# A change to a kernel

A Trainium2 kernel in Tile for eight cores. Each change is traced through the code before it is run; then its result is given, and at the end why.

## The inputs

From the reference program:

~~~python
kernel_name = 'mk_macaron_d1_jaxref_r8_2745a8'
_drawn_inputs = setup_float32
def setup_float32(seed: int=0):
    np.random.seed(seed)
    _w = jnp.asarray
    def _L0_attn_setup():
        import jax, jax.numpy as jnp
        import numpy as np
        import math
        HIDDEN = 256
        NUM_HEADS = 16
        HEAD_SIZE = HIDDEN // NUM_HEADS
        BATCH = 2
        SEQ = 256
        key = jax.random.key(0)
        k_x, k_wq, k_bq, k_wo, k_bo = jax.random.split(key, 5)
        scale_in = 1.0 / math.sqrt(HIDDEN)
        return {'x': jax.random.normal(k_x, (BATCH, SEQ, HIDDEN), dtype=jnp.float32), 'Wqkv': jax.random.normal(k_wq, (HIDDEN, 3 * HIDDEN), dtype=jnp.float32) * scale_in, 'bqkv': jax.random.normal(k_bq, (3 * HIDDEN,), dtype=jnp.float32) * 0.01, 'Wo': jax.random.normal(k_wo, (HIDDEN, HIDDEN), dtype=jnp.float32) * scale_in, 'bo': jax.random.normal(k_bo, (HIDDEN,), dtype=jnp.float32) * 0.01}
    _L0_attn_in = _L0_attn_setup()
    def _L0_ffn_setup():
        import jax, jax.numpy as jnp
        import numpy as np
        HIDDEN = 256
        N_EXPERTS = 8
        N_SHARED = 2
        TOP_K = 2
        MOE_FF = 176
        SHARED_FF = N_SHARED * MOE_FF
        SCALE = 2.5
        BATCH, SEQ = (2, 128)
        key = jax.random.key(0)
        ks = jax.random.split(key, 8)
        s = 0.02
        return {'hidden_states': jax.random.normal(ks[0], (BATCH, SEQ, HIDDEN), jnp.float32), 'gate_w': jax.random.normal(ks[1], (N_EXPERTS, HIDDEN), jnp.float32) * s, 'shared_wg': jax.random.normal(ks[2], (SHARED_FF, HIDDEN), jnp.float32) * s, 'shared_wu': jax.random.normal(ks[3], (SHARED_FF, HIDDEN), jnp.float32) * s, 'shared_wd': jax.random.normal(ks[4], (HIDDEN, SHARED_FF), jnp.float32) * s, 'exp_wg': jax.random.normal(ks[5], (N_EXPERTS, MOE_FF, HIDDEN), jnp.float32) * s, 'exp_wu': jax.random.normal(ks[6], (N_EXPERTS, MOE_FF, HIDDEN), jnp.float32) * s, 'exp_wd': jax.random.normal(ks[7], (N_EXPERTS, HIDDEN, MOE_FF), jnp.float32) * s}
    _L0_ffn_in = _L0_ffn_setup()
    _d = {'L0_attn_x': _L0_attn_in['x'], 'L0_attn_Wqkv': _L0_attn_in['Wqkv'], 'L0_attn_bqkv': _L0_attn_in['bqkv'], 'L0_attn_Wo': _L0_attn_in['Wo'], 'L0_attn_bo': _L0_attn_in['bo'], 'L0_ffn_gate_w': _L0_ffn_in['gate_w'], 'L0_ffn_shared_wg': _L0_ffn_in['shared_wg'], 'L0_ffn_shared_wu': _L0_ffn_in['shared_wu'], 'L0_ffn_shared_wd': _L0_ffn_in['shared_wd'], 'L0_ffn_exp_wg': _L0_ffn_in['exp_wg'], 'L0_ffn_exp_wu': _L0_ffn_in['exp_wu'], 'L0_ffn_exp_wd': _L0_ffn_in['exp_wd']}
    _x0 = _d['L0_attn_x']
    _d['L0_attn_x'] = jax.random.normal(jax.random.fold_in(jax.random.key(0), 1), (4, 512, 256), dtype=_x0.dtype)
    del _x0
    return _d
def setup_float32(seed=0):
    import zlib
    import numpy as np
    out = dict(_drawn_inputs(seed))
    spreads = {}
    factors = {'L0_attn_bqkv': 4.878,
     'L0_attn_bo': 5.872,
     'L0_ffn_gate_w': 8.569,
     'L0_ffn_shared_wg': 2.893,
     'L0_ffn_shared_wu': 2.862,
     'L0_ffn_shared_wd': 2.857,
     'L0_ffn_exp_wg': 2.721,
     'L0_ffn_exp_wu': 2.692,
     'L0_ffn_exp_wd': 2.679}
    for name, (base, spread) in spreads.items():
        noise = np.random.default_rng([zlib.crc32(name.encode()), seed]).standard_normal(out[name].shape)
        drawn = base * np.exp(spread * noise) if base else spread * noise
        out[name] = jnp.asarray(drawn.astype(out[name].dtype))
    for name, factor in factors.items():
        out[name] = (out[name] * factor).astype(out[name].dtype)
    return out
def setup_inputs():
    return {k: jnp.asarray(v).astype(jnp.bfloat16) for k, v in setup_float32(0).items()}
~~~

## The kernel

This version passes the check below. Lines that stand in the diff are not repeated here, as marked.

~~~python
import numpy as np
import ml_dtypes
import concourse.bass as bass
import concourse.tile as tile
from concourse import mybir
from concourse.kernels.custom_comms.operand import DstId, remote_transfer
from concourse.libnrt import (
    PhysicalAddress,
    get_dma_mask_from_physical,
    logical_to_physical_core_id,
)
from concourse.masks import make_identity
F32 = mybir.dt.float32
BF = mybir.dt.bfloat16
ALU = mybir.AluOpType
ACT = mybir.ActivationFunctionType
AX = mybir.AxisListType
PSUM = bass.MemoryType.PSUM
LNEXP = "natural_log_exp_and_others"
NODE = 128
FF = 1408
FFT = 1760
NCH = 14
def input_shard_spec():
    return {"L0_attn_x": (("core_a", "core_b"), None, None)}
def _target(arm, rank):
    lg = arm.logical - arm.logical % 8 + rank
    ph = logical_to_physical_core_id(lg, arm.node_id_4, trn_type="TRN2")
    src = arm.pa.phys
    return PhysicalAddress.from_phys(ph), get_dma_mask_from_physical(src, ph)
def kernel(tc: tile.TileContext, ins: dict, outs: list) -> None:
    nc = tc.nc
    v, s, g, t, sy = nc.vector, nc.scalar, nc.gpsimd, nc.tensor, nc.sync
# ... lines 34 to 45 stand in the diff
        tc.tile_pool(name="big", bufs=1) as bp,
# ... lines 47 to 88 stand in the diff
        idb = cp.tile([128, 128], BF, name="idb")
# ... lines 90 to 190 stand in the diff
                v.max(out=m8[:], in_=sc[:])
                den = wk.tile([128, 1], F32, name="den")
# ... lines 193 to 265 stand in the diff
            g.tensor_copy(
# ... lines 267 to 300 stand in the diff
            for arm in tc.SwitchCoreId([mybir.EngineType.Pool], n=4 * NODE):
                pa, mk = _target(arm, (arm.logical % 8) ^ 1)
                assert mk == 0xFFFF, mk
                cc.remote_dma(
                    xTp[:], xT2[:], remote_sem=cc.sems[0], pid=pa.pnc, routing_id=pa.rid, dma_engine_mask=mk
# ... lines 306 to 428 stand in the diff
~~~

## The check

Each version is built for the chip and then run in the instruction-level simulator with its race detector on. The run must end, and the outputs must be finite and agree with the reference within bounds. A version can fail by a data race, a semaphore race, a deadlock, NaN or inf, wrong values, a read of memory that it has not written, or a refusal by the build. The simulator fills memory that was never written with NaN and refuses most reads of bytes that still belong to an earlier tile. Tile gives a tile its slot at its first write; tiles of one tag take their slots in the order in which the code first writes them, while other ready work may be reordered; a deadlock over slots is found when the kernel is built.

## Change 1, to the kernel above

~~~diff
--- before.py
+++ after.py
@@ -34,12 +34,11 @@
     out = outs[0]
     x_in = ins["L0_attn_x"]
     jreg = sy.partition_id() % 2
-    tri = np.tril(np.ones((128, 128), np.float32))
-    m = np.zeros((2, 128, 512), np.float32)
+    u = np.arange(64)
+    m = np.zeros((2, 128, 64), np.float32)
     for j in range(2):
-        m[j, :, 256:384] = np.where(tri > 0, 0, -40000.0)
-        pm = tri if j == 1 else np.tril(np.ones((128, 128)), -1)
-        m[j, :, 384:512] = np.where(pm > 0, 0, -40000.0)
+        m[j, 0:64] = u[:, None] <= u[None, :]
+        m[j, 64:128] = (u[:, None] <= u[None, :]) if j == 1 else (u[:, None] < u[None, :])
     mask_d = nc.inline_tensor(m.astype(ml_dtypes.bfloat16), name="maskc")
     with (
         tc.tile_pool(name="const", bufs=1) as cp,
@@ -47,42 +46,42 @@
         tc.tile_pool(name="work", bufs=3) as wk,
         tc.tile_pool(name="ps", bufs=1, space=PSUM) as ps,
     ):
+        def a_tile(dt=F32):
+            return ps.tile([128, 2, 512 if dt == F32 else 1024], dt, name="psa", tag="A", bufs=3)
+        def o_tile(dt=F32):
+            return ps.tile([128, 512 if dt == F32 else 1024], dt, name="pso", tag="O", bufs=2)
+        s.preload_act_table_set(LNEXP)
+        gw = cp.tile([8, 256], BF, name="gw")
+        s.dma_start(out=gw[:], in_=ins["L0_ffn_gate_w"][:, :])
         x0 = bp.tile([128, 2, 256], BF, name="x0")
         sy.dma_start(
             out=x0[:],
             in_=x_in[0].rearrange("(k p j) d -> j p k d", k=2, p=128)[bass.ds(jreg, 1)],
         )
-        gw = cp.tile([8, 256], BF, name="gw")
-        s.dma_start(out=gw[:], in_=ins["L0_ffn_gate_w"][:, :])
-        wnat = {}
-        for nm, eng in (("wg", sy), ("wu", s)):
-            w_ = bp.tile([128, NCH, 256], BF, name=nm + "n")
-            wnat[nm] = w_
-            eng.dma_start(
-                out=w_[:, 0:11, :],
-                in_=ins["L0_ffn_exp_" + nm].rearrange("e f d -> (e f) d").rearrange("(c p) d -> p c d", p=128),
-            )
-            eng.dma_start(
-                out=w_[:, 11:13, :],
-                in_=ins["L0_ffn_shared_" + nm][0:256, :].rearrange("(c p) d -> p c d", p=128),
-            )
-            eng.dma_start(out=w_[0:96, 13, :], in_=ins["L0_ffn_shared_" + nm][256:352, :])
-        wdn = bp.tile([128, 2, FFT], BF, name="wdn")
-        for k in range(2):
-            (sy, s)[k].dma_start(
-                out=wdn[:, k, 0:FF].rearrange("p (e f) -> p e f", e=8),
-                in_=ins["L0_ffn_exp_wd"][:, k * 128 : (k + 1) * 128, :].rearrange("e p f -> p e f"),
-            )
-        sy.dma_start(out=wdn[:, :, FF:], in_=ins["L0_ffn_shared_wd"].rearrange("(k p) f -> p k f", p=128))
+        wS, wE = {}, {}
+        for nm in ("wg", "wu"):
+            wS[nm] = bp.tile([128, 2, 384], BF, name=nm + "S")
+            wE[nm] = bp.tile([128, 2, FF], BF, name=nm + "E")
+            g.memset(wS[nm][:, :, 352:], 0.0)
+        for nm in ("wg", "wu"):
+            sy.dma_start_transpose(out=wS[nm][:, :, 0:352], in_=ins["L0_ffn_shared_" + nm][:, :])
+        for nm in ("wg", "wu"):
+            sy.dma_start_transpose(
+                out=wE[nm][:], in_=ins["L0_ffn_exp_" + nm].rearrange("e f d -> (e f) d")
+            )
+        wdn = bp.tile([128, 8, 2, 176], BF, name="wdn")
+        s.dma_start(out=wdn[:], in_=ins["L0_ffn_exp_wd"].rearrange("e (p r) f -> p e (r f)", r=2))
+        sdn = bp.tile([128, 2, 352], BF, name="sdn")
+        s.dma_start(out=sdn[:], in_=ins["L0_ffn_shared_wd"].rearrange("(p r) f -> p r f", r=2))
         wqkv = bp.tile([128, 2, 768], BF, name="wqkv")
         s.dma_start(out=wqkv[:], in_=ins["L0_attn_Wqkv"].rearrange("(k p) f -> p k f", p=128))
         wo = bp.tile([128, 2, 256], BF, name="wo")
-        sy.dma_start(out=wo[:], in_=ins["L0_attn_Wo"].rearrange("(k p) f -> p k f", p=128))
+        g.dma_start(out=wo[:], in_=ins["L0_attn_Wo"].rearrange("(k p) f -> p k f", p=128))
         brow = cp.tile([1, 768], BF, name="brow")
-        s.dma_start(out=brow[:], in_=ins["L0_attn_bqkv"].rearrange("(o f) -> o f", o=1))
+        g.dma_start(out=brow[:], in_=ins["L0_attn_bqkv"].rearrange("(o f) -> o f", o=1))
         bo = cp.tile([1, 256], BF, name="bo")
-        sy.dma_start(out=bo[:], in_=ins["L0_attn_bo"].rearrange("(o f) -> o f", o=1))
-        mask = cp.tile([128, 512], BF, name="mask")
+        g.dma_start(out=bo[:], in_=ins["L0_attn_bo"].rearrange("(o f) -> o f", o=1))
+        mask = cp.tile([128, 64], BF, name="mask")
         sy.dma_start(out=mask[:], in_=mask_d[bass.ds(jreg, 1)].rearrange("o p f -> (o p) f"))
         idf = cp.tile([128, 128], F32, name="idf")
         make_identity(nc, idf[:])
@@ -90,101 +89,42 @@
         v.tensor_copy(out=idb[:], in_=idf[:])
         epsb = cp.tile([128, 1], F32, name="epsb")
         v.memset(epsb[:], 1e-5)
-        ones = cp.tile([1, 128], BF, name="ones")
+        ones = cp.tile([128, 128], BF, name="ones")
         v.memset(ones[:], 1.0)
-        s.preload_act_table_set(LNEXP)
-        def tr_tile(dt=BF):
-            return ps.tile([128, 1024 if dt == BF else 512], dt, name="trp", tag="tr", bufs=2)
-        def mm_tile():
-            return ps.tile([128, 512], F32, name="mmp", tag="mm", bufs=4)
-        def acc_tile():
-            return ps.tile([128, 512], F32, name="accp", tag="acc", bufs=2)
-        evn = [0]
-        def evac(dst, src):
-            evn[0] += 1
-            if evn[0] % 2:
-                v.tensor_copy(out=dst, in_=src)
-            else:
-                s.copy(out=dst, in_=src)
         gwT = cp.tile([128, 2, 8], F32, name="gwT")
-        p = tr_tile()
+        p = o_tile(BF)
         for k in range(2):
             t.transpose(p[:, k * 8 : k * 8 + 8], gw[:, k * 128 : (k + 1) * 128], idb[0:8, 0:8])
         v.tensor_copy(out=gwT[:], in_=p[:, 0:16].rearrange("p (k e) -> p k e", k=2))
-        wT = {}
-        def prep_gu():
-            for nm in ("wg", "wu"):
-                wT[nm] = bp.tile([128, 2, NCH * 128], BF, name=nm + "T")
+        def ln_block(x, b, xn):
+            st = wk.tile([128, 6], F32, name="st")
+            mv = wk.tile([128, 2], F32, name="mv")
+            rs = wk.tile([128, 1], F32, name="rs")
+            v.bn_stats(out=st[:], in_=x[:, b, :])
+            v.bn_aggr(out=mv[:], in_=st[:])
+            s.activation(out=rs[:], in_=mv[:, 1:2], func=ACT.Ln, bias=epsb[:])
+            s.activation(out=rs[:], in_=rs[:], func=ACT.Exp, scale=-0.5)
+            v.tensor_scalar(
+                out=xn[:], in0=x[:, b, :], scalar1=mv[:, 0:1], scalar2=rs[:], op0=ALU.subtract, op1=ALU.mult
+            )
+        def ln_router(x, nm):
+            xT = bp.tile([128, 2, 256], BF, name="xT" + nm)
+            wb = bp.tile([128, 2, 256], BF, name="wb" + nm)
+            for b in range(2):
+                xn = wk.tile([128, 256], F32, name="xn")
+                ln_block(x, b, xn)
+                p = o_tile()
                 for k in range(2):
-                    for c0 in range(0, NCH, 7):
-                        p = tr_tile()
-                        for c in range(c0, c0 + 7):
-                            r = 96 if c == 13 else 128
-                            t.transpose(
-                                p[:, (c - c0) * 128 : (c - c0) * 128 + r],
-                                wnat[nm][0:r, c, k * 128 : (k + 1) * 128],
-                                idb[0:r, 0:r],
-                            )
-                        n = 7 * 128 - (32 if c0 == 7 else 0)
-                        evac(wT[nm][:, k, c0 * 128 : c0 * 128 + n], p[:, 0:n])
-        def prep_d():
-            wT["wd"] = bp.tile([128, NCH, 256], BF, name="wdT")
-            for c0 in range(0, NCH, 4):
-                cs = range(c0, min(c0 + 4, NCH))
-                p = tr_tile()
-                for c in cs:
-                    r = 96 if c == 13 else 128
-                    for k in range(2):
-                        t.transpose(
-                            p[0:r, (c - c0) * 256 + k * 128 : (c - c0) * 256 + (k + 1) * 128],
-                            wdn[:, k, c * 128 : c * 128 + r],
-                            idb[:],
-                        )
-                n = len(cs) - (c0 == 12)
-                evac(wT["wd"][:, c0 : c0 + n, :], p[:, 0 : n * 256].rearrange("p (c d) -> p c d", d=256))
-                if c0 == 12:
-                    evac(wT["wd"][0:96, 13, :], p[0:96, 256:512])
-        def ln(x, nm):
-            xn = bp.tile([128, 2, 256], F32, name="xn" + nm)
-            for k in range(2):
-                st = wk.tile([128, 6], F32, name="st")
-                mv = wk.tile([128, 2], F32, name="mv")
-                rs = wk.tile([128, 1], F32, name="rs")
-                v.bn_stats(out=st[:], in_=x[:, k, :])
-                v.bn_aggr(out=mv[:], in_=st[:])
-                s.activation(out=rs[:], in_=mv[:, 1:2], func=ACT.Ln, bias=epsb[:])
-                s.activation(out=rs[:], in_=rs[:], func=ACT.Exp, scale=-0.5)
-                v.tensor_scalar(
-                    out=xn[:, k, :], in0=x[:, k, :], scalar1=mv[:, 0:1], scalar2=rs[:], op0=ALU.subtract, op1=ALU.mult
-                )
-            p = tr_tile(F32)
-            for k in range(2):
-                for b in range(2):
-                    t.transpose(
-                        p[:, k * 256 + b * 128 : k * 256 + (b + 1) * 128],
-                        xn[:, b, k * 128 : (k + 1) * 128],
-                        idf[:],
-                    )
-            pv = p[:].rearrange("p (k f) -> p k f", k=2)
-            xT = bp.tile([128, 2, 256], BF, name="xT" + nm)
-            v.tensor_copy(out=xT[:], in_=pv)
-            return xT, pv
-        def router(pv, nm):
-            x32 = bp.tile([128, 2, 256], F32, name="x32" + nm)
-            s.copy(out=x32[:], in_=pv)
-            ws = []
-            for b in range(2):
-                p = mm_tile()
+                    t.transpose(p[:, k * 128 : (k + 1) * 128], xn[:, k * 128 : (k + 1) * 128], idf[:])
+                pv = p[:, 0:256].rearrange("p (k f) -> p k f", k=2)
+                x32 = wk.tile([128, 2, 128], F32, name="x32")
+                s.copy(out=x32[:], in_=pv)
+                v.tensor_copy(out=xT[:, :, b * 128 : (b + 1) * 128], in_=pv)
+                pl = o_tile()
                 for k in range(2):
-                    t.matmul(
-                        p[:, 0:8],
-                        lhsT=x32[:, k, b * 128 : (b + 1) * 128],
-                        rhs=gwT[:, k, :],
-                        start=(k == 0),
-                        stop=(k == 1),
-                    )
+                    t.matmul(pl[:, 0:8], lhsT=x32[:, k, :], rhs=gwT[:, k, :], start=(k == 0), stop=(k == 1))
                 sc = wk.tile([128, 8], F32, name="sc")
-                s.activation(out=sc[:], in_=p[:, 0:8], func=ACT.Exp, scale=-1.0)
+                s.activation(out=sc[:], in_=pl[:, 0:8], func=ACT.Exp, scale=-1.0)
                 v.tensor_scalar(out=sc[:], in0=sc[:], scalar1=1.0, scalar2=None, op0=ALU.add)
                 v.reciprocal(out=sc[:], in_=sc[:])
                 m8 = wk.tile([128, 8], F32, name="m8")
@@ -193,73 +133,99 @@
                 v.tensor_tensor(out=den[:], in0=m8[:, 0:1], in1=m8[:, 1:2], op=ALU.add)
                 v.tensor_scalar(out=den[:], in0=den[:], scalar1=1e-20, scalar2=0.8, op0=ALU.add, op1=ALU.mult)
                 v.reciprocal(out=den[:], in_=den[:])
-                w = bp.tile([128, 8], F32, name=f"w{nm}{b}")
+                w = wk.tile([128, 8], F32, name="w")
                 v.scalar_tensor_tensor(
                     out=w[:], in0=sc[:], scalar=m8[:, 1:2], in1=sc[:], op0=ALU.is_ge, op1=ALU.mult
                 )
-                v.tensor_scalar(out=w[:], in0=w[:], scalar1=den[:], scalar2=None, op0=ALU.mult)
-                ws.append(w)
-            return ws
-        def ffn(x, xT, ws, xo, nm):
-            for b in range(2):
-                h = bp.tile([128, FFT], BF, name=f"h{nm}{b}")
-                for gi in range(5):
-                    pg, pu = mm_tile(), mm_tile()
-                    for pp, wn in ((pg, "wg"), (pu, "wu")):
+                w16 = wk.tile([128, 8, 16], BF, name="w16")
+                v.tensor_scalar(
+                    out=w16[:],
+                    in0=w[:].unsqueeze(2).broadcast_to((128, 8, 16)),
+                    scalar1=den[:],
+                    scalar2=None,
+                    op0=ALU.mult,
+                )
+                pw = o_tile(BF)
+                t.transpose(pw[:, 0:128], w16[:].rearrange("p e i -> p (e i)"), idb[:])
+                v.tensor_copy(
+                    out=wb[:, :, b * 128 : (b + 1) * 128], in_=pw[:, 0:128].unsqueeze(1).broadcast_to((128, 2, 128))
+                )
+            return xT, wb
+        wd = {}
+        def prep_d():
+            wd["t"] = bp.tile([128, NCH, 256], BF, name="wdT")
+            g.memset(wd["t"][96:128, 2, :], 0.0)
+            wdr = bp.tile([128, 2, FF], BF, name="wdr")
+            for r in range(2):
+                v.tensor_copy(out=wdr[:, r, :].rearrange("p (e f) -> p e f", e=8), in_=wdn[:, :, r, :])
+            for c0 in (0, 3, 7, 11):
+                cs = range(c0, {0: 3, 3: 7, 7: 11, 11: 14}[c0])
+                p = o_tile(BF)
+                for c in cs:
+                    for r in range(2):
+                        o = ((c - c0) * 2 + r) * 128
+                        if c < 3:
+                            n = min(128, 352 - c * 128)
+                            src = sdn[:, r, c * 128 : c * 128 + n]
+                        else:
+                            n = 128
+                            src = wdr[:, r, c - 3 : FF : 11]
+                        t.transpose(p[0:n, o : o + 128], src, idb[:])
+                for c in ([0, 1], [2]) if c0 == 0 else (list(cs),):
+                    n = 96 if c == [2] else 128
+                    src = p[0:n, (c[0] - c0) * 256 : (c[-1] + 1 - c0) * 256].rearrange(
+                        "p (c r d) -> p c r d", r=2, d=128
+                    )
+                    dst = wd["t"][0:n, c[0] : c[-1] + 1, :].rearrange("p c (d r) -> p c r d", r=2)
+                    if c0 == 0:
+                        v.tensor_scalar(out=dst, in0=src, scalar1=0.5, scalar2=None, op0=ALU.mult)
+                    elif c0 == 7:
+                        s.copy(out=dst, in_=src)
+                    else:
+                        v.tensor_copy(out=dst, in_=src)
+        def w_chunk(nm, c, k):
+            if c < 3:
+                return wS[nm][:, k, c * 128 : (c + 1) * 128]
+            return wE[nm][:, k, c - 3 : FF : 11]
+        def ffn(x, xT, wb, xo, nm):
+            hs = []
+            for pr in range(7):
+                P = a_tile()
+                for i in range(2):
+                    for gu, wn in ((0, "wg"), (1, "wu")):
                         for k in range(2):
                             t.matmul(
-                                pp[:, 0:352],
-                                lhsT=xT[:, k, b * 128 : (b + 1) * 128],
-                                rhs=wT[wn][:, k, gi * 352 : (gi + 1) * 352],
+                                P[:, gu, i * 256 : (i + 1) * 256],
+                                lhsT=w_chunk(wn, 2 * pr + i, k),
+                                rhs=xT[:, k, :],
                                 start=(k == 0),
                                 stop=(k == 1),
                             )
-                    sg = wk.tile([128, 352], BF, name="sg")
-                    s.activation(out=sg[:], in_=pg[:, 0:352], func=ACT.Silu)
-                    if gi < 4:
-                        for e in range(2):
-                            sl = slice(e * 176, (e + 1) * 176)
-                            v.scalar_tensor_tensor(
-                                out=h[:, gi * 352 + e * 176 : gi * 352 + (e + 1) * 176],
-                                in0=pu[:, sl],
-                                scalar=ws[b][:, 2 * gi + e : 2 * gi + e + 1],
-                                in1=sg[:, sl],
-                                op0=ALU.mult,
-                                op1=ALU.mult,
-                            )
-                    else:
-                        v.scalar_tensor_tensor(
-                            out=h[:, 1408:], in0=pu[:, 0:352], scalar=0.5, in1=sg[:], op0=ALU.mult, op1=ALU.mult
-                        )
-                hT = bp.tile([128, NCH, 128], BF, name=f"hT{nm}{b}")
-                for c0 in range(0, NCH, 7):
-                    p = tr_tile()
-                    for c in range(c0, c0 + 7):
-                        r = 96 if c == 13 else 128
-                        t.transpose(
-                            p[0:r, (c - c0) * 128 : (c - c0 + 1) * 128], h[:, c * 128 : c * 128 + r], idb[:]
-                        )
-                    n = 7 - (c0 == 7)
-                    evac(hT[:, c0 : c0 + n, :], p[:, 0 : n * 128].rearrange("p (c d) -> p c d", d=128))
-                    if c0 == 7:
-                        evac(hT[0:96, 13, :], p[0:96, 768:896])
-                po = acc_tile()
+                sg = wk.tile([128, 2, 256], BF, name="sg")
+                s.activation(out=sg[:].rearrange("p i f -> p (i f)"), in_=P[:, 0, :], func=ACT.Silu)
+                if pr >= 1:
+                    i0 = 1 if pr == 1 else 0
+                    v.tensor_tensor(out=sg[:, i0:, :], in0=sg[:, i0:, :], in1=wb[:, i0:, :], op=ALU.mult)
+                h = bp.tile([128, 512], BF, name=f"h{pr}", tag=f"h{pr}")
+                v.tensor_tensor(out=h[:], in0=P[:, 1, :], in1=sg[:].rearrange("p i f -> p (i f)"), op=ALU.mult)
+                hs.append(h)
+            for b in range(2):
+                po = o_tile()
                 for c in range(NCH):
-                    r = 96 if c == 13 else 128
+                    o = (c % 2) * 256 + b * 128
                     t.matmul(
                         po[:, 0:256],
-                        lhsT=hT[0:r, c, :],
-                        rhs=wT["wd"][0:r, c, :],
+                        lhsT=hs[c // 2][:, o : o + 128],
+                        rhs=wd["t"][:, c, :],
                         start=(c == 0),
                         stop=(c == NCH - 1),
                     )
                 v.tensor_tensor(out=xo[:, b, :], in0=po[:, 0:256], in1=x[:, b, :], op=ALU.add)
-        xT1, pv1 = ln(x0, "a")
-        ws1 = router(pv1, "a")
-        prep_gu()
+        xT1, wb1 = ln_router(x0, "a")
         prep_d()
         x1 = bp.tile([128, 2, 256], F32, name="x1")
-        ffn(x0, xT1, ws1, x1, "a")
+        ffn(x0, xT1, wb1, x1, "a")
+        s.preload_act_table_set(LNEXP)
         qw = bp.tile([128, 2, 2, 16, 32], BF, name="qw")
         g.memset(qw[:], 0.0)
         for qk in range(2):
@@ -267,34 +233,56 @@
                 out=qw[:, :, qk, :, 0:16],
                 in_=wqkv[:, :, qk * 256 : (qk + 1) * 256].rearrange("p k (h n) -> p k h n", h=16),
             )
+        wop = bp.tile([128, 4, 256], BF, name="wop")
+        g.memset(wop[:], 0.0)
+        for j in range(4):
+            g.dma_start(
+                out=wop[32 * j : 32 * j + 16, :, :],
+                in_=ins["L0_attn_Wo"].rearrange("(c j i) d -> j i c d", j=4, i=16)[j],
+            )
+        Vp = bp.tile([128, 4, 16, 32], BF, name="Vp")
+        g.memset(Vp[:], 0.0)
         bpad = cp.tile([1, 2, 16, 32], BF, name="bpad")
         g.memset(bpad[:], 0.0)
         g.tensor_copy(out=bpad[:, :, :, 0:16], in_=brow[:, 0:512].rearrange("o (q h n) -> o q h n", q=2, h=16))
-        pb = mm_tile()
+        pb = o_tile()
         bpv = bpad[:].rearrange("o q h n -> o (q h n)")
         for c in range(8):
             t.matmul(pb[:, c : c + 1], lhsT=bpv[:, c * 128 : (c + 1) * 128], rhs=ones[0:1, 0:1], start=True, stop=True)
-        bcol = cp.tile([128, 8], F32, name="bcol")
-        v.tensor_copy(out=bcol[:], in_=pb[:, 0:8])
-        pb2 = mm_tile()
         for c in range(2):
             t.matmul(
-                pb2[:, c : c + 1],
+                pb[:, 8 + c : 9 + c],
                 lhsT=brow[:, 512 + c * 128 : 512 + (c + 1) * 128],
                 rhs=ones[0:1, 0:1],
                 start=True,
                 stop=True,
             )
+        bcol = cp.tile([128, 8], F32, name="bcol")
+        v.tensor_copy(out=bcol[:], in_=pb[:, 0:8])
         bvc = cp.tile([128, 2], BF, name="bvc")
-        v.tensor_copy(out=bvc[:], in_=pb2[:, 0:2])
-        pb3 = acc_tile()
+        v.tensor_copy(out=bvc[:], in_=pb[:, 8:10])
+        pb3 = o_tile()
         for c in range(2):
-            t.matmul(pb3[0:1, 0:256], lhsT=bvc[:, c : c + 1], rhs=wo[:, c, :], start=(c == 0), stop=False)
-        t.matmul(pb3[0:1, 0:256], lhsT=ones[0:1, 0:1], rhs=bo[:], start=False, stop=True)
-        bof = cp.tile([1, 2, 256], BF, name="bof")
-        v.tensor_copy(out=bof[:, 0, :], in_=pb3[0:1, 0:256])
-        v.tensor_tensor(out=bof[:, 1, :], in0=pb3[0:1, 0:256], in1=bof[:, 0, :], op=ALU.subtract)
-        xT2, _ = ln(x1, "b")
+            t.matmul(
+                pb3[:, 0:256],
+                lhsT=bvc[:, c : c + 1].broadcast_to((128, 128)),
+                rhs=wo[:, c, :],
+                start=(c == 0),
+                stop=False,
+            )
+        t.matmul(pb3[:, 0:256], lhsT=ones[0:1, :], rhs=bo[:], start=False, stop=True)
+        bob = cp.tile([128, 256], F32, name="bob")
+        v.tensor_copy(out=bob[:], in_=pb3[:, 0:256])
+        xT2 = bp.tile([128, 2, 256], BF, name="xTb")
+        for b in range(2):
+            xn = wk.tile([128, 256], BF, name="xnb")
+            ln_block(x1, b, xn)
+            p = o_tile(BF)
+            for k in range(2):
+                t.transpose(p[:, k * 128 : (k + 1) * 128], xn[:, k * 128 : (k + 1) * 128], idb[:])
+            v.tensor_copy(
+                out=xT2[:, :, b * 128 : (b + 1) * 128], in_=p[:, 0:256].rearrange("p (k f) -> p k f", k=2)
+            )
         xTp = bp.tile([128, 2, 256], BF, name="xTp")
         with tc.collective(replica_groups=[list(range(8))], shared_outs=[xTp[:]], sems=2) as cc:
             passed = cc.remote_sem_update_broadcast(cc.sems[1]).ins
@@ -306,123 +294,154 @@
                 )
             cc.wait_inc(cc.sems[0], 16, acquire=[xTp[:]])
             cc.wait_inc(cc.sems[1], passed.remote_sem_inc(), acquire=[xTp[:]])
+        g.tensor_tensor(
+            out=x1[:], in0=x1[:], in1=bob[:].unsqueeze(1).broadcast_to((128, 2, 256)), op=ALU.add
+        )
         qT = bp.tile([128, 4, 256], BF, name="qT")
-        kT = bp.tile([128, 4, 512], BF, name="kT")
-        V = bp.tile([128, 4, 256], BF, name="V")
+        kT = bp.tile([128, 4, 4, 2, 64], BF, name="kT")
         qwv = qw[:].rearrange("p k q h n -> p k q (h n)")
-        for c in range(4):
-            p = mm_tile()
-            for k in range(2):
-                t.matmul(
-                    p[:, 0:256], lhsT=qwv[:, k, 0, c * 128 : (c + 1) * 128], rhs=xT2[:, k, :], start=(k == 0), stop=(k == 1)
-                )
-            v.tensor_scalar(out=qT[:, c, :], in0=p[:, 0:256], scalar1=bcol[:, c : c + 1], scalar2=None, op0=ALU.add)
-        for src, o in ((xT2, 0), (xTp, 1)):
+        def proj(qk, src):
+            p = a_tile()
             for c in range(4):
-                p = mm_tile()
                 for k in range(2):
                     t.matmul(
-                        p[:, 0:256],
-                        lhsT=qwv[:, k, 1, c * 128 : (c + 1) * 128],
+                        p[:, c // 2, (c % 2) * 256 : (c % 2 + 1) * 256],
+                        lhsT=qwv[:, k, qk, c * 128 : (c + 1) * 128],
                         rhs=src[:, k, :],
                         start=(k == 0),
                         stop=(k == 1),
                     )
-                v.tensor_scalar(
-                    out=kT[:, c, :].rearrange("p (k o f) -> p k o f", k=2, o=2)[:, :, o, :],
-                    in0=p[:, 0:256].rearrange("p (k f) -> p k f", k=2),
-                    scalar1=bcol[:, 4 + c : 5 + c],
-                    scalar2=None,
-                    op0=ALU.add,
-                )
-            p = mm_tile()
-            for b in range(2):
+                dst = qT[:, c, :] if qk == 0 else kT[:, c, :, int(src is xTp), :]
+                pin = p[:, c // 2, (c % 2) * 256 : (c % 2 + 1) * 256]
+                if qk:
+                    pin = pin.rearrange("p (k f) -> p k f", k=4)
+                bias = bcol[:, 4 * qk + c : 4 * qk + c + 1]
+                if c % 2:
+                    s.activation(out=dst, in_=pin, func=ACT.Identity, bias=bias)
+                else:
+                    v.tensor_scalar(out=dst, in0=pin, scalar1=bias, scalar2=None, op0=ALU.add)
+        def proj_v(src):
+            p = a_tile()
+            o = 64 * int(src is xTp)
+            for kb in range(4):
                 for k in range(2):
                     t.matmul(
-                        p[:, b * 256 : (b + 1) * 256],
-                        lhsT=src[:, k, b * 128 : (b + 1) * 128],
+                        p[o : o + 64, kb // 2, (kb % 2) * 256 : (kb % 2 + 1) * 256],
+                        lhsT=src[:, k, kb * 64 : (kb + 1) * 64],
                         rhs=wqkv[:, k, 512:768],
                         start=(k == 0),
                         stop=(k == 1),
                     )
-            v.tensor_copy(
-                out=V[:].rearrange("p (k o) f -> p k o f", k=2)[:, :, o, :],
-                in_=p[:].rearrange("p (k f) -> p k f", k=2),
-            )
+            for i in range(2):
+                dst = Vp[o : o + 64, 2 * i : 2 * i + 2, :, 0:16]
+                pin = p[o : o + 64, i, :].rearrange("p (k h n) -> p k h n", k=2, h=16)
+                if i:
+                    s.copy(out=dst, in_=pin)
+                else:
+                    v.tensor_copy(out=dst, in_=pin)
+        proj(0, xT2)
+        proj(1, xT2)
+        proj_v(xT2)
+        proj(1, xTp)
+        proj_v(xTp)
+        oT = bp.tile([128, 4, 256], BF, name="oT")
+        mk4 = mask[:].unsqueeze(1).broadcast_to((128, 4, 64))
+        def smm(dst, c, j, kb):
+            sl = slice(32 * j, 32 * j + 32)
+            t.matmul(
+                dst,
+                lhsT=kT[sl, c, kb].rearrange("p o f -> p (o f)"),
+                rhs=qT[sl, c, 64 * kb : 256],
+                start=True,
+                stop=True,
+            )
+        for c in range(4):
+            pts = []
+            for jj in range(2):
+                P = a_tile()
+                for kb in range(2):
+                    for j in range(2):
+                        smm(P[:, j, 256 * kb : 256 * kb + 256 - 64 * kb], c, 2 * jj + j, kb)
+                pt = wk.tile([128, 2, 512], BF, name=f"pt{jj}")
+                s.activation(out=pt[:, :, 0:448], in_=P[:, :, 0:448], func=ACT.Exp, scale=0.25)
+                dg = pt[:].rearrange("p b (z f) -> p (b z) f", z=2)[:, :, 0:64]
+                v.tensor_tensor(out=dg, in0=dg, in1=mk4, op=ALU.mult)
+                pts.append(pt)
+            P = a_tile()
+            for kb in (2, 3):
+                for j in (0, 2, 1, 3):
+                    o = (j % 2) * 256 + (kb - 2) * 128
+                    smm(P[:, j // 2, o : o + 256 - 64 * kb], c, j, kb)
+            pt = wk.tile([128, 4, 256], BF, name="pt2")
+            s.activation(
+                out=pt[:, :, 0:192],
+                in_=P[:].rearrange("p b (z f) -> p (b z) f", z=2)[:, :, 0:192],
+                func=ACT.Exp,
+                scale=0.25,
+            )
+            for i in range(2):
+                dg = pt[:, :, i * 128 : i * 128 + 64]
+                v.tensor_tensor(out=dg, in0=dg, in1=mk4, op=ALU.mult)
+            def p_of(j, kb):
+                if kb < 2:
+                    return pts[j // 2][:, j % 2, 256 * kb : 256 * kb + 256 - 64 * kb]
+                return pt[:, j, (kb - 2) * 128 : (kb - 2) * 128 + 256 - 64 * kb]
+            os_ = o_tile()
+            for sm in range(2):
+                for kb in range(4):
+                    for j in range(4):
+                        t.matmul(
+                            os_[32 * j : 32 * j + 32, sm * 256 + 64 * kb : (sm + 1) * 256],
+                            lhsT=ones[:, 0:32] if sm else Vp[:, kb, 4 * c + j, :],
+                            rhs=p_of(j, kb),
+                            start=(kb == 0),
+                            stop=(kb == 3),
+                            skip_group_check=True,
+                        )
+            rec = wk.tile([128, 256], F32, name="rec")
+            v.reciprocal(out=rec[:], in_=os_[:, 256:512])
+            v.tensor_tensor(out=oT[:, c, :], in0=os_[:, 0:256], in1=rec[:], op=ALU.mult)
         x2 = bp.tile([128, 2, 256], F32, name="x2")
         for b in range(2):
-            nk = 256 * (b + 1)
-            po = acc_tile()
-            rsum = bp.tile([128, 16], F32, name=f"rsum{b}")
-            for h in range(16):
-                c, j = h // 4, h % 4
-                sl = slice(32 * j, 32 * j + 32)
-                p = mm_tile()
+            pw = o_tile()
+            for c in range(4):
                 t.matmul(
-                    p[:, 0:nk], lhsT=qT[sl, c, b * 128 : (b + 1) * 128], rhs=kT[sl, c, 0:nk], start=True, stop=True
+                    pw[:, 0:256], lhsT=oT[:, c, b * 128 : (b + 1) * 128], rhs=wop[:, c, :], start=(c == 0), stop=(c == 3)
                 )
-                ss = wk.tile([128, 512], F32, name="ss")
-                mx = wk.tile([128, 1], F32, name="mx")
-                v.tensor_tensor(out=ss[:, 0:nk], in0=p[:, 0:nk], in1=mask[:, 512 - nk :], op=ALU.add)
-                v.tensor_reduce(out=mx[:], in_=ss[:, 0:nk], axis=AX.X, op=ALU.max)
-                v.tensor_scalar(out=mx[:], in0=mx[:], scalar1=-0.25, scalar2=None, op0=ALU.mult)
-                pe = wk.tile([128, 512], BF, name="pe")
-                s.activation(
-                    out=pe[:, 0:nk],
-                    in_=ss[:, 0:nk],
-                    func=ACT.Exp,
-                    scale=0.25,
-                    bias=mx[:],
-                    accum_out=rsum[:, h : h + 1],
-                )
-                pt = tr_tile()
-                for kb in range(nk // 128):
-                    t.transpose(pt[:, kb * 128 : (kb + 1) * 128], pe[:, kb * 128 : (kb + 1) * 128], idb[:])
-                pT = wk.tile([128, 512], BF, name="pT")
-                s.copy(out=pT[:, 0:nk], in_=pt[:, 0:nk])
-                for kb in range(nk // 128):
-                    t.matmul(
-                        po[:, h * 16 : (h + 1) * 16],
-                        lhsT=pT[:, kb * 128 : (kb + 1) * 128],
-                        rhs=V[:, kb, h * 16 : (h + 1) * 16],
-                        start=(kb == 0),
-                        stop=(kb == nk // 128 - 1),
-                    )
-            rr = wk.tile([128, 16], F32, name="rr")
-            v.reciprocal(out=rr[:], in_=rsum[:])
-            o = wk.tile([128, 16, 16], BF, name="o")
-            v.tensor_tensor(
-                out=o[:],
-                in0=po[:, 0:256].rearrange("p (h n) -> p h n", h=16),
-                in1=rr[:].unsqueeze(2).broadcast_to((128, 16, 16)),
-                op=ALU.mult,
-            )
-            pt = tr_tile()
-            ov = o[:].rearrange("p h n -> p (h n)")
-            for k in range(2):
-                t.transpose(pt[:, k * 128 : (k + 1) * 128], ov[:, k * 128 : (k + 1) * 128], idb[:])
-            oT = wk.tile([128, 256], BF, name="oT")
-            v.tensor_copy(out=oT[:], in_=pt[:, 0:256])
-            pw = mm_tile()
-            for k in range(2):
-                t.matmul(pw[:, 0:256], lhsT=oT[:, k * 128 : (k + 1) * 128], rhs=wo[:, k, :], start=(k == 0), stop=False)
-            for i in range(2):
-                t.matmul(pw[:, 0:256], lhsT=ones[:], rhs=bof[:, i, :], start=False, stop=(i == 1))
             v.tensor_tensor(out=x2[:, b, :], in0=pw[:, 0:256], in1=x1[:, b, :], op=ALU.add)
-        xT3, pv3 = ln(x2, "c")
-        ws3 = router(pv3, "c")
+        xT3, wb3 = ln_router(x2, "c")
         y = bp.tile([128, 2, 256], BF, name="y")
-        ffn(x2, xT3, ws3, y, "c")
+        ffn(x2, xT3, wb3, y, "c")
         every = bp.tile([128, 8, 512], BF, name="every")
         with tc.collective(replica_groups=[list(range(8))], shared_outs=[every[:]], sems=1) as cc:
-            cc.remote_dma_broadcast_einops(
-                every[:], y[:].rearrange("p k d -> p (k d)"), remote_sem=cc.sems[0], repeat="R p f -> S p R f"
-            )
-            cc.wait_inc(cc.sems[0], 16, acquire=[every[:]])
-        ov = out.rearrange("b (k p j) d -> p b k j d", k=2, p=128)
-        ev = every[:].rearrange("p (b j) (k d) -> p b j k d", b=4, k=2)
-        i = 0
-        for b in range(4):
-            for j in range(2):
-                (sy, s)[i % 2].dma_start(out=ov[:, b, :, j, :], in_=ev[:, b, j, :, :])
-                i += 1
+            for arm in tc.SwitchCoreId([mybir.EngineType.Pool], n=4 * NODE):
+                pa, mk = _target(arm, 0)
+                r = arm.logical % 8
+                n = bin(mk).count("1")
+                if r:
+                    cc.remote_dma(
+                        every[:, r, :],
+                        y[:].rearrange("p k d -> p (k d)"),
+                        remote_sem=cc.sems[0],
+                        pid=pa.pnc,
+                        routing_id=pa.rid,
+                        dma_engine_mask=mk,
+                    )
+                else:
+                    cc.wait_entry_barrier(synchronizes=[every[:]])
+                    tot = 0
+                    for q in range(1, 8):
+                        lg = arm.logical + q
+                        ph = logical_to_physical_core_id(lg, arm.node_id_4, trn_type="TRN2")
+                        tot += bin(get_dma_mask_from_physical(ph, arm.pa.phys)).count("1")
+                    cc.wait_inc(cc.sems[0], tot, acquire=[every[:]])
+        with tc.If(nc.partition_id() == 0):
+            ov = out.rearrange("b (k p j) d -> p b k j d", k=2, p=128)
+            ev = every[:].rearrange("p (b j) (k d) -> p b j k d", b=4, k=2)
+            sy.dma_start(out=ov[:, 0, :, 0, :], in_=y[:])
+            i = 0
+            for b in range(4):
+                for j in range(2):
+                    if b + j:
+                        (sy, s)[i % 2].dma_start(out=ov[:, b, :, j, :], in_=ev[:, b, j, :, :])
+                        i += 1
~~~

### Trace

1. Hunks in order.
 - The mask becomes 0/1, [2,128,64].
 - PSUM pools become tag A (3 × [128,2,512] F32) and tag O (2 × one bank). Weights load by `dma_start_transpose` into `wS`/`wE`; `wdn`, `sdn` and `ones` get new shapes.
 - `ln_router` replaces ln and router and emits `wb`. `prep_d` builds `wd["t"]`. `ffn` computes h already transposed.
 - `wop`, `Vp` and `bob` are new; `x1` gets `bob` added.
 - proj/proj_v and attention use transposed scores without a max.
 - The final broadcast becomes a gather to rank 0, with output under `tc.If`.

2. PSUM space. An A tile is 2×512×4 = 4 KiB, two banks, times 3 = 6. An O tile is 2 KiB (512 F32 or 1024 BF), times 2 = 2. The total is 8 banks, exactly all of them.

3. Can tag O or A deadlock? In `ln_router`, p, pl, pw take slots 0, 1, 0. p's readers are `s.copy` and `v.tensor_copy`, neither needing pw. In attention, the two score tiles and the third take the three A slots, and each exp frees one. `os_` takes one O slot and is freed by `rec` and `oT`. In `ffn`, the seven h tiles have seven tags, so all are held until both `po` loops; the second call waits only for finished matmuls. No cycle appears.

4. Do expert chunks agree? `wE[nm][:, k, c - 3 : FF : 11]` picks rows 11p+(c-3). For c=3, p=0 gives row 0; for c=13, p=127 gives 1407. The expert is 11p//176 = p//16. `w16` transposed puts expert e on partitions 16e..16e+15, so `wb` matches. At pr=1 the chunks are 2 and 3, and `i0 = 1` leaves shared chunk 2 unweighted. Chunk 2 columns 96..127 read the memset zeros at `wS[..., 352:]`, so h is 0 there, and `wd["t"][96:128, 2, :]` is zeroed. No unwritten row is read.

5. `prep_d`: wdn partition p, index r holds d=2p+r. The transpose leaves chunk rows on partitions and p in columns; `"p c (d r) -> p c r d"` writes column 2p+r. For c0=0 three chunks fill 768 of 1024 columns, [2] reads only its 96 rows, and scale 0.5 falls on shared chunks alone. Experts get 1/(0.8·sum), which is 1.25/sum = 0.5·2.5/sum. The last block, 11..13, also fills 768. The scaling agrees.

6. Transposing DMAs: inputs [352,256] and [1408,256] are bf16; 352 = 22·16 and 1408 = 88·16. Destination pitch is 768 or 2816 bytes, both multiples of 32. All four issue from `sy`, one stream, meeting the Trainium skill's DMA page: HWDGE, SBUF destination, 2-byte dtype, 16-multiple rows. How `dma_start_transpose` maps 256 columns onto [128,2] is not printed; d = k·128+p is the natural reading. `wdn` pairs a 4-D destination with a (128,8,352) source of equal count; the passing `x0` load also pairs unequal ranks, but whether the builder accepts this split is not printed.

7. Mask: token = 2·local+j. Own keys need u≤query; partner keys need u≤query for j=1 and u<query for j=0. The constants say that, with key on partitions. In the first part kb=0 fills 0:256, kb=1 fills 256:448, and exp reads 0:448. In the second, kb=2 fills 128 columns at 0, kb=3 fills 64 at 128, and exp reads 0:192. Diagonal slices are 0 and 256, then 0 and 128. Every byte read was written. Without a max, scores scaled by 0.25 are about unit size, so exp stays finite, and each query keeps its own key.

8. Accumulation in `os_`: `start=(kb == 0)` at quadrant j clears that quadrant's bits and writes 256 columns; kb=1..3 add to 64·kb onward. sm=1 starts after sm=0 ended, so clearing bits harms no open group. Outputs at 32j are different column tiles, which the PSUM page permits in one bank.

9. Do score matmuls from different row tiles share a bank? In the first part j=0 goes to bank 0 and j=1 to bank 1, one row tile each. In the third tile, `smm(P[:, j // 2, o : ...])` with order (0,2,1,3) puts row tiles 0 and 1 in bank 0 and 2 and 3 in bank 1. Adjacent matmuls alternate banks, yet j=0 and j=1 are only one apart. The skill's PSUM page says different row tiles may not access one bank at the same time, and no semaphore separates them. On silicon this is an open hazard. The columns are disjoint (0 and 256), so no bytes conflict; it becomes a failure only if the simulator overlaps row tiles. Nothing printed settles that.

10. V and bias: proj_v writes partitions o..o+63 with o=0 or 64, matching the [own, partner] rows of kT. Vp columns 16..31 are memset, so those oT rows are 0 times a finite reciprocal, and wop's matching rows are zero. Row 32j+i, c of wop is Wo row (4c+j)·16+i, matching the heads. `bob` is bv·Wo+bo on all 128 partitions; `x1` takes it through SBUF on GpSimd and is read by the x2 add afterwards. LN of x1 is traced earlier, so Tile orders that write after it.

11. Gather: ranks 1..7 write `every[:, r, :]` on rank 0. Rank 0 sums mask popcounts over q=1..7 into `tot`, with source and destination ordered as in `_target`; the first collective's 0xFFFF with 16 agrees with one increment per engine. Rank 0 sends nothing, so it calls `cc.wait_entry_barrier`. Row 0 of `every` stays unwritten, but `if b + j` skips it and `y` is stored instead. Other ranks store nothing; whether their `out` is compared is not printed.

12. `h`, `sg` and `P` readers: Silu reads bank 0 of P and the multiply reads bank 1. `p` in proj has v and s on one bank for c=0 and 1, which Tile serializes. The ACT table set that Silu needs is loaded by the build.

13. Weighing: arithmetic, coverage and slots close. The riskiest access is the third score tile's shared bank in step 9; its bytes are disjoint and adjacent issues alternate banks, which closes it for data but not for row-tile overlap. After it come the rank-0-only output and the transpose mapping. The forecast is a pass, with a PSUM conflict the likeliest failure.

Verdict before the run: it passes the check (chance of passing: 62 in 100).

### Result

The version failed with a data race.

~~~text
concourse.bass_interp.WorkerRaceCondition: Worker process crashed during simulation: 1 (exit code 1), 2 (exit code 1), 3 (exit code 1), 4 (exit code 1), 5 (exit code 1), 8 (exit code 1)
Worker 1 raised bass_rust.PsumBankConflict: PSUM bank conflict (core 0): PE WRITE(psa_1062) and the earlier PE WRITE(psa_1062) both use PSUM bank 2, partitions 0-31, and nothing orders them: the earlier instruction is PE instruction #372 and engine PE is only synchronized with PE instructions through #358. PSUM collision: two Tensor Engine matmuls from different row tiles (stationary operands at SBUF partitions 0 and 32, tiling mode 32x128) write the same PSUM bank quadrant (partitions 0-127 and 0-127) without ordering. The PE array runs different row tiles of one tiling mode concurrently; on  [cut]
Prior Instruction I-1063 :  PE Matmult wait:S[Activation_88]>=28 out=[dt.float32@psa_1062_set:[[1024, 128], [1, 128]]] in=[dt.bfloat16@qT_982_set+128:[[1024, 32], [1, 128]], dt.bfloat16@kT_983_set+256:[[2048, 32], [1, 128]]] start_tensor_calc=True stop_tensor_calc=True tile_size=(32, 128) tile_position=(0, 0) ldweights=False  layer=timed_kernel
Current Instruction I-1065 :  PE Matmult out=[dt.float32@psa_1062_set+256:[[1024, 128], [1, 128]]] in=[dt.bfloat16@qT_982_set+32896:[[1024, 32], [1, 128]], dt.bfloat16@kT_983_set+65792:[[2048, 32], [1, 128]]] start_tensor_calc=True stop_tensor_calc=True tile_size=(32, 128) tile_position=(32, 0) ldweights=False  layer=timed_kernel
Prior Instruction Traceback:
File "kernel.py", line 374, in kernel
smm(P[:, j // 2, o : o + 256 - 64 * kb], c, j, kb)
File "kernel.py", line 351, in smm
t.matmul(
~~~

## Trying a fix

Step 9 found it. I-1063 (tile_position (0, 0)) and I-1065 ((32, 0)) are `j` 0 and 1 at `kb` 2, both in PSUM bank 2 of `psa_1062`; the message is cut. A repair must give each row tile its own bank, hence two A tiles.

~~~diff
--- before.py
+++ after.py
@@ -368,16 +368,17 @@
                 v.tensor_tensor(out=dg, in0=dg, in1=mk4, op=ALU.mult)
                 pts.append(pt)
-            P = a_tile()
-            for kb in (2, 3):
-                for j in (0, 2, 1, 3):
-                    o = (j % 2) * 256 + (kb - 2) * 128
-                    smm(P[:, j // 2, o : o + 256 - 64 * kb], c, j, kb)
             pt = wk.tile([128, 4, 256], BF, name="pt2")
-            s.activation(
-                out=pt[:, :, 0:192],
-                in_=P[:].rearrange("p b (z f) -> p (b z) f", z=2)[:, :, 0:192],
-                func=ACT.Exp,
-                scale=0.25,
-            )
+            for jj in range(2):
+                P = a_tile()
+                for kb in (2, 3):
+                    for j in range(2):
+                        o = (kb - 2) * 128
+                        smm(P[:, j, o : o + 256 - 64 * kb], c, 2 * jj + j, kb)
+                s.activation(
+                    out=pt[:, 2 * jj : 2 * jj + 2, 0:192],
+                    in_=P[:, :, 0:192],
+                    func=ACT.Exp,
+                    scale=0.25,
+                )
             for i in range(2):
                 dg = pt[:, :, i * 128 : i * 128 + 64]
~~~

Each bank of a score tile now takes one row tile, and a slot is rewritten only after its exp has read it. Tag A keeps three slots and eight banks stay the total; four score tiles per `c` rotate without a cycle. `pt` keeps its layout, so `p_of` and the mask multiply still fit. The first fault may have hidden one in the `os_` sums, the gather's count `tot` or the output stored under `tc.If`; these weigh most. Chance of passing: 70 in 100.

The patched version passed the check.

The run confirms the cause and the cure; the patched version was not run on a chip. Each bank of the far score tiles now holds one row tile. It gives up the single exp over four heads and uses a fourth score tile per `c` on three A slots. "A repair must give each row tile its own bank" is too strong: the message also allows ordering the writes. The near score tiles needed no mending.

## Why change 1 failed

The Trainium skill's PSUM page sets the rule: different row tiles may not access one bank at the same time, and software must order them. Before the change each head's scores had their own one-bank `mm_tile()`, so no bank held two row tiles between reads. Silicon is at risk too: the page measured error 1004 for such writes at four or more fp32 columns per matmul.

The trace in hindsight. Step 9 found the exact pair and quoted the rule, then let it go. It wrote that the columns are disjoint "so no bytes conflict" and that failure needs the simulator to overlap row tiles. Step 13 said alternating banks close it "for data". Neither is a closing line. The PSUM page sets the rule by bank and quadrant, not by bytes, and requires software synchronization between row tiles. The printed loop holds no wait between j=0 and j=1, and a matmul to another bank in between orders nothing, so the step already had what it needed.

Step 8 holds: `os_` uses all 128 contraction rows, so its four outputs are column tiles only. In step 7 the conditions on own and partner keys and the column ranges recount correctly, and the patched version keeps both. Step 3's slot order in `ln_router` leaves out the O tile that `gwT` uses first. With the two slots taken in turn, p, pl and pw of the first block take 1, 0, 1 and those of the second 0, 1, 0. Its conclusion stands: the build found no deadlock, since the run reached the simulator. Step 1 lists `sdn` among the tensors that get new shapes; the change adds it.

The doubts in steps 6 and 11, over the transpose mapping, the `wdn` load and the output stored on rank 0 alone, led to no failure: the patched version keeps those lines and passes.

To carry over. When matmuls contract over slices of fewer than 128 partitions, list the start partition of the stationary operand for every write into each PSUM bank. Two different row tiles of one tiling mode in one bank and quadrant with nothing ordering them are a fault, even with disjoint columns or another bank's matmul between them.
